# Dense aggregation phase of a two-block GNN kernel: node degrees by a Vector reduce and one matmul per column chunk, adjacency conversion run ahead, output normalisation interleaved with aggregation

A Trainium2 kernel in raw Bass, reviewed for correctness before it was run.

## The reference

~~~python
import numpy as np
import jax
import jax.numpy as jnp
def _softmax(x, axis=-1):
    return jax.nn.softmax(x, axis=axis)
def _gelu(x):
    return jax.nn.gelu(x, approximate=True)
def _silu(x):
    return jax.nn.silu(x)
def _sigmoid(x):
    return jax.nn.sigmoid(x)
def _layernorm(x, axis=-1, eps=1e-05):
    m = jnp.mean(x, axis=axis, keepdims=True)
    v = jnp.var(x, axis=axis, keepdims=True)
    return (x - m) / jnp.sqrt(v + eps)
def _scatter_add(tgt, idx, src, axis=0):
    return tgt.at[idx].add(src)
def _segment_sum(src, seg, n):
    return jax.ops.segment_sum(src, seg, n)
kernel_name = 'mk_gnn_resnorm_d2_gnn_r8_10e588'
def setup_inputs(seed: int=0):
    np.random.seed(seed)
    _w = jnp.asarray
    def _rec_inputs():
        import jax
        import jax.numpy as jnp
        _gk = jax.random.key(seed)
        x = -8.776e-05 + 1 * jax.random.normal(jax.random.fold_in(_gk, 1), (2500, 256), jnp.float32)
        _s = jax.random.randint(jax.random.fold_in(_gk, 2), (40000,), 0, 2500, jnp.int32)
        _d = jax.random.randint(jax.random.fold_in(_gk, 3), (40000,), 0, 2500, jnp.int32)
        _loop = jnp.arange(2500, dtype=jnp.int32)
        src = jnp.concatenate([_s, _d, _loop])
        dst = jnp.concatenate([_d, _s, _loop])
        _o = jnp.argsort(dst, stable=True)
        src = src[_o]
        dst = dst[_o]
        edge_type_8 = jax.random.randint(jax.random.fold_in(_gk, 13), (82500,), 0, 8, jnp.int32)
        edge_weight1 = jax.random.uniform(jax.random.fold_in(_gk, 14), (82500, 1), jnp.float32, 0.0, 0.999994)
        return (x, src, dst, edge_type_8, edge_weight1)
    x, src, dst, edge_type_8, edge_weight1 = _rec_inputs()
    def _L0_gnn_setup():
        import jax, jax.numpy as jnp
        import numpy as np
        N_NODES = 2500
        N_EDGES = 40000
        D = 256
        R = 8
        B = 8
        L = 2
        key = jax.random.key(seed)
        ks = jax.random.split(key, 8)
        feat = jax.random.normal(ks[0], (N_NODES, D), dtype=jnp.float32)
        norm = jax.random.uniform(ks[1], (N_EDGES, 1), dtype=jnp.float32)
        basis = jax.random.normal(ks[2], (L, B, D, D), dtype=jnp.float32) * 0.02
        coeff = jax.random.normal(ks[3], (L, R, B), dtype=jnp.float32)
        bias = jnp.zeros((L, D), dtype=jnp.float32)
        src = jax.random.randint(ks[4], (N_EDGES,), 0, N_NODES, dtype=jnp.int32)
        dst = jax.random.randint(ks[5], (N_EDGES,), 0, N_NODES, dtype=jnp.int32)
        etype = jax.random.randint(ks[6], (N_EDGES,), 0, R, dtype=jnp.int32)
        return {'feat': feat, 'norm': norm, 'basis': basis, 'coeff': coeff, 'bias': bias, 'src': src, 'dst': dst, 'etype': etype}
    _L0_gnn_all = _L0_gnn_setup()
    _L0_gnn_in = {k: v for k, v in _L0_gnn_all.items() if k in ('basis', 'coeff', 'bias')}
    del _L0_gnn_all
    def _L1_gnn_setup():
        import jax, jax.numpy as jnp
        import numpy as np
        N_NODES = 6250
        N_EDGES = 100000
        IN_CH = 256
        HID_CH = 256
        OUT_CH = 256
        N_LAYERS = 3
        key = jax.random.key(seed)
        ks = jax.random.split(key, 8)
        s_in = 1.0 / np.sqrt(IN_CH)
        s_h = 1.0 / np.sqrt(HID_CH)
        return {'x': jax.random.normal(ks[0], (N_NODES, IN_CH), dtype=jnp.float32), 'W_in': jax.random.normal(ks[1], (IN_CH, HID_CH), dtype=jnp.float32) * s_in, 'b_in': jnp.zeros((HID_CH,), dtype=jnp.float32), 'W_agg': jax.random.normal(ks[2], (N_LAYERS, HID_CH, HID_CH), dtype=jnp.float32) * s_h, 'W_self': jax.random.normal(ks[3], (N_LAYERS, HID_CH, HID_CH), dtype=jnp.float32) * s_h, 'b_hid': jnp.zeros((N_LAYERS, HID_CH), dtype=jnp.float32), 'W_out': jax.random.normal(ks[4], (HID_CH, OUT_CH), dtype=jnp.float32) * s_h, 'b_out': jnp.zeros((OUT_CH,), dtype=jnp.float32), 'edge_index': jax.random.randint(ks[5], (2, N_EDGES), 0, N_NODES, dtype=jnp.int64)}
    _L1_gnn_all = _L1_gnn_setup()
    _L1_gnn_in = {k: v for k, v in _L1_gnn_all.items() if k in ('W_in', 'b_in', 'W_agg', 'W_self', 'b_hid', 'W_out', 'b_out')}
    del _L1_gnn_all
    return {'x': x, 'src': src, 'dst': dst, 'edge_type_8': edge_type_8, 'edge_weight1': edge_weight1, 'L0_gnn_basis': _L0_gnn_in['basis'], 'L0_gnn_coeff': _L0_gnn_in['coeff'], 'L0_gnn_bias': _L0_gnn_in['bias'], 'L1_gnn_W_in': _L1_gnn_in['W_in'], 'L1_gnn_b_in': _L1_gnn_in['b_in'], 'L1_gnn_W_agg': _L1_gnn_in['W_agg'], 'L1_gnn_W_self': _L1_gnn_in['W_self'], 'L1_gnn_b_hid': _L1_gnn_in['b_hid'], 'L1_gnn_W_out': _L1_gnn_in['W_out'], 'L1_gnn_b_out': _L1_gnn_in['b_out']}
def reference(x, src, dst, edge_type_8, edge_weight1, L0_gnn_basis, L0_gnn_coeff, L0_gnn_bias, L1_gnn_W_in, L1_gnn_b_in, L1_gnn_W_agg, L1_gnn_W_self, L1_gnn_b_hid, L1_gnn_W_out, L1_gnn_b_out):
    import jax
    import jax.numpy as jnp
    def _L0_gnn_ref(feat, norm, basis, coeff, bias, src, dst, etype):
        import jax, jax.numpy as jnp
        import numpy as np
        N_NODES = 2500
        N_EDGES = 40000
        D = 256
        R = 8
        B = 8
        L = 2
        h = feat
        for l in range(L):
            W = jnp.einsum('rb,bio->rio', coeff[l], basis[l])
            all_h = jnp.einsum('ni,rio->rno', h, W)
            msg = all_h[etype, src] * norm
            agg = jax.ops.segment_sum(msg, dst, num_segments=N_NODES)
            h = agg + bias[l]
            if l < L - 1:
                h = jax.nn.relu(h)
        return h
    def _L1_gnn_ref(x, W_in, b_in, W_agg, W_self, b_hid, W_out, b_out, edge_index):
        import jax, jax.numpy as jnp
        import numpy as np
        N_NODES = 6250
        N_EDGES = 100000
        IN_CH = 256
        HID_CH = 256
        OUT_CH = 256
        N_LAYERS = 3
        n = x.shape[0]
        dst = edge_index[0]
        src = edge_index[1]
        n_layers = W_agg.shape[0]
        h = x @ W_in + b_in
        deg = jax.ops.segment_sum(jnp.ones_like(dst, dtype=h.dtype), dst, num_segments=n)
        deg = jnp.maximum(deg, 1.0)[:, None]
        for l in range(n_layers):
            agg = jax.ops.segment_sum(h[src], dst, num_segments=n) / deg
            h = jax.nn.relu(agg @ W_agg[l] + h @ W_self[l] + b_hid[l])
        return h @ W_out + b_out
    edge_index = jnp.stack([src, dst])
    x = _layernorm(x + _L0_gnn_ref(x, edge_weight1, L0_gnn_basis, L0_gnn_coeff, L0_gnn_bias, src, dst, edge_type_8), axis=-1)
    x = _layernorm(x + _L1_gnn_ref(x, L1_gnn_W_in, L1_gnn_b_in, L1_gnn_W_agg, L1_gnn_W_self, L1_gnn_b_hid, L1_gnn_W_out, L1_gnn_b_out, edge_index), axis=-1)
    return x
_drawn_inputs = setup_inputs
def setup_inputs(seed=0):
    import zlib
    import numpy as np
    out = dict(_drawn_inputs(seed))
    spreads = {'L0_gnn_bias': (0.0, 0.267),
     'L1_gnn_b_in': (0.0, 0.1),
     'L1_gnn_b_hid': (0.0, 0.1),
     'L1_gnn_b_out': (0.0, 0.1)}
    factors = {}
    for name, (base, spread) in spreads.items():
        noise = np.random.default_rng([zlib.crc32(name.encode()), seed]).standard_normal(out[name].shape)
        drawn = base * np.exp(spread * noise) if base else spread * noise
        out[name] = jnp.asarray(drawn.astype(out[name].dtype))
    for name, factor in factors.items():
        out[name] = (out[name] * factor).astype(out[name].dtype)
    return out
~~~

## The kernel before

This version passed the check below.

Parts that the change does not touch are left out, as marked.

~~~python
from contextlib import ExitStack
import concourse.bass as bass
from concourse import mybir
F32 = mybir.dt.float32
BF16 = mybir.dt.bfloat16
F32R = mybir.dt.float32r
U8 = mybir.dt.uint8
F16 = mybir.dt.float16
I32 = mybir.dt.int32
ALU = mybir.AluOpType
ACT = mybir.ActivationFunctionType
AX = mybir.AxisListType.X
RMAX = bass.bass_isa.ReduceOp.max
N = 2500
D = 256
E = 82500
R = 8
T = 645
LASTP = E - (T - 1) * 128
TA = 3
NA = 215
SW = 10
TW = SW * TA
NW = 22
ZC = 144
NB = 320
NS = 8 * NB
JB = 20
PB = 125
CH = 500
NC = 5
NG = 16
NSL = 8
AHEAD = 6
NR = 8
EPS = 1e-5
class Queues:
    def __init__(self, sems):
# ... lines 39 to 41 left out
        self.seen = {}
    def wait(self, eng, *events):
        for ev in events:
            if ev is None:
                continue
            sem, v = ev
            if self.seen.get((eng, sem), 0) < v:
                self.seen[(eng, sem)] = v
                self.ops[eng].append(lambda e, s=self.sems[sem], v=v: e.wait_ge(s, v))
    def op(self, eng, fn, *events, sig=True):
        self.wait(eng, *events)
        if not sig:
            self.ops[eng].append(fn)
            return None
        s = self.sems[eng]
        self.ops[eng].append(lambda e: fn(e).then_inc(s, 1))
        self.n[eng] = self.n.get(eng, 0) + 1
        return eng, self.n[eng]
    def dma(self, eng, fn, sem, *events):
        self.wait(eng, *events)
        s = self.sems[sem]
        self.ops[eng].append(lambda e: fn(e).then_inc(s, 16))
        self.n[sem] = self.n.get(sem, 0) + 16
        return sem, self.n[sem]
class Names:
    pass
class Relay:
    def __init__(self, sems):
        self.sems = sems
        self.top = []
        self.at = [self.top]
    def step(self, eng, fn):
        self.at[-1].append((eng, fn))
    def loop(self, name, count, fill):
# ... lines 76 to 82 left out
    def engines(self, body):
# ... lines 84 to 86 left out
        return got
    def emit(self, eng, e, body, after, v):
        for n, item in enumerate(body):
            nxt = self.first(body[n + 1]) if n + 1 < len(body) else after
# ... lines 91 to 111 left out
def general(relay, m):
# ... lines 113 to 179 left out
    def sage(l):
        def f():
# ... lines 182 to 189 left out
            dve(lambda e, v: e.tensor_tensor(m.y[0:PB, :], m.bank[3][0:PB, 0:256], m.brow4[0:PB, 1 + l, :], ALU.add))
            dve(lambda e, v: e.tensor_scalar(m.y, m.y, 0.0, None, ALU.max))
            sp(lambda e, v: e.dma_start(rows(m.H[l + 1], v), m.y[0:PB, :]))
        return f
    def last():
# ... lines 195 to 201 left out
        sp(lambda e, v: e.dma_start(rows(m.out, v), m.z[0:PB, :]))
    dve(lambda e, v: e.memset(m.onef, 1.0))
    dve(lambda e, v: e.tensor_copy(m.df, m.di))
    dve(lambda e, v: e.tensor_copy(m.sf, m.si))
# ... lines 206 to 209 left out
    for l, W in ((0, m.W1), (1, m.W2)):
        for r in range(R):
            for b in range(R):
                o = W[:, :, r * 256:(r + 1) * 256]
                c = m.cf[:, l * 64 + r * 8 + b:l * 64 + r * 8 + b + 1]
                i_ = m.bas[l][:, b, :, :]
                if b == 0:
                    dve(lambda e, v, o=o, c=c, i_=i_: e.tensor_scalar(o, i_, c, None, ALU.mult))
                else:
                    dve(lambda e, v, o=o, c=c, i_=i_: e.scalar_tensor_tensor(o, i_, c, o, ALU.mult, ALU.add))
    sp(lambda e, v: e.dma_start(m.brow, m.b_rows.to_broadcast([128, 4 * D])))
    dve(lambda e, v: e.memset(m.wone, 1.0))
# ... lines 222 to 225 left out
    def body():
        dve(lambda e, v: e.memset(m.base, 0.0))
        last()
    relay.loop("k", JB, body)
    dve(lambda e, v: e.memset(m.base, 0.0))
def program(nc, x, srcT, dstT, etT, wT, large, small, basis, coeff, bias, W_in, b_in, W_agg, W_self,
            b_rows, W_out, b_out, out):
    def dram(name, shape, dt=F32):
        return nc.dram_tensor(name, shape, dt, kind="Internal").ap()
# ... lines 235 to 238 left out
    H = [dram(f"H{i}_", (N, D)) for i in range(4)]
    with ExitStack() as ctx:
        def sb(n, s, d):
            return ctx.enter_context(nc.sbuf_tensor(n, s, d))
        names = (["pe", "act", "dve", "pool"] + [f"g{i}" for i in range(NG)]
                 + ["edge", "base", "wts", "bas0", "bas1", "aw", "h1", "x1", "xw0", "xw1", "ar", "k_pe", "k_act", "k_dve",
                    "k_pool", "k_sp", "k_end", "k_dma", "k_gather"] + [f"xs{i}" for i in range(4)] + [f"o{i}" for i in range(4)])
        sems = {n: ctx.enter_context(nc.semaphore("s_" + n)) for n in names}
        Q = Queues(sems)
        op, dma = Q.op, Q.dma
        size = {F32: 4, I32: 4, BF16: 2, F16: 2, U8: 1}
        def lay(reg, *items):
            off, got = 0, []
            for shape, dt in items:
                n = 1
                for s in shape:
                    n *= s
                nb = (n * size[dt] + 31) // 32 * 32
                assert off + nb <= reg.shape[1] * 4, (shape, off + nb)
                v = reg[:, off // 4:(off + nb) // 4]
                v = (v if dt == F32 else v.bitcast(dt))[:, 0:n]
                if len(shape) == 2:
                    v = v.rearrange("p (a b) -> p a b", b=shape[1])
                elif len(shape) == 3:
                    v = v.rearrange("p (a b c) -> p a b c", b=shape[1], c=shape[2])
                got.append(v)
                off += nb
            return got
        wts = sb("wts", [128, 8, 2, 256], F32)
        idn = sb("idn", [128, 128], F32)
        oner = sb("oner", [128, 128], F32R)
        iot = sb("iot", [128, 128], F32)
        iotN = sb("iotN", [128, NB], F16)
        ip = sb("ip", [128, 1], F32)
        eps = sb("eps", [128, 1], F32)
        zero = sb("zero", [128, 1], F32)
        b1 = sb("b1", [128, 256], F32)
        b2 = sb("b2", [128, 256], F32)
        bo = sb("bo", [128, 256], F32)
        bT = sb("bT", [128, 8], F32)
        cf = sb("cf", [128, 128], F32)
        c1 = sb("c1", [128, T], F32)
        bcol = sb("bcol", [128, T], F32)
        c2 = sb("c2", [128, T], F32)
        wgt = sb("wgt", [128, T], F32)
        di = sb("di", [128, T], I32)
        si = sb("si", [128, T], I32)
        ei = sb("ei", [128, T], I32)
        ba = sb("ba", [128, NW], F32)
        bai = sb("bai", [128, NW], I32)
        pd1 = sb("pd1", [128, NW], F32)
        ba2 = sb("ba2", [128, NA], F32)
# ... lines 291 to 296 left out
        sm = sb("sm", [128, 4, 4], F32)
        rdeg = sb("rdeg", [128, N], F32)
        hT = sb("hT", [128, 2, N], F32)
        RX = sb("RX", [128, 12800], F32)
        bas0, bas1, W1 = lay(RX, ((8, 2, 256), F32), ((8, 2, 256), F32), ((2, 2048), F32))
        bas = [bas0, bas1]
        A_sb = lay(RX, ((JB, N), U8))[0]
        df, sf, dl, aq = lay(hT[:, :, :].rearrange("p k n -> p (k n)"), *[((T,), F32)] * 4)
        with ExitStack() as inner:
            RY = inner.enter_context(nc.sbuf_tensor("RY", [128, 20480], F32))
        (W2, G, S, Zs, ZA, Pg, hw, h1w, xw, xT, Ew, Mr, Nr, Aw, Aw8, E2) = lay(
            RY, ((2, 2048), F32), ((NG, 256), F32), ((NSL, 128), F32), ((2, 256), F32), ((2, 16 * ZC), F32), ((2, 256), F32),
            ((2, 256), F32), ((2, 256), F32), ((2, 256), F32), ((2, 256), F32), ((2, 128), F32), ((NSL, 128), BF16),
            ((NSL, NB), BF16), ((4, NB), BF16), ((4, NB), U8), ((2, 128), BF16))
        ZA = ZA.rearrange("p s (q c) -> p s q c", c=ZC)
        hs = sb("hs", [128, JB, 2, 256], F32R)
        Ar = sb("Ar", [128, NR, CH], F32R)
        agT = sb("agT", [128, 2, 2, CH], F32)
        yb = sb("yb", [128, 4, 256], F32)
        ob = sb("ob", [128, 4, 256], F32)
        x1b = sb("x1b", [128, 4, 256], F32)
        bank = [ctx.enter_context(nc.psum_tensor(f"bank{i}", [128, 512], F32)) for i in range(8)]
        for t_, s_ in ((di, dstT), (ei, etT), (wgt, wT)):
            ld = dma("sp", lambda e, t_=t_, s_=s_: e.dma_start(t_[:, :], s_), "edge")
        dma("act", lambda e: e.dma_start(ba2i[:, :], small.to_broadcast([128, NA])), "base")
        dma("act", lambda e: e.dma_start(bai[:, :], large.to_broadcast([128, NW])), "base")
        ldb = dma("act", lambda e: e.dma_start(si[:, :], srcT), "base")
        dma("act", lambda e: e.dma_start(cf[:, :], coeff.to_broadcast([128, 128])), "bas0")
        ldbas = [dma("act", lambda e, l=l: e.dma_start(bas[l], basis[l].rearrange("b (k p) o -> p b k o", p=128)), f"bas{l}")
                 for l in range(2)]
        for i, w in enumerate([W_in, W_agg[0], W_self[0], W_agg[1], W_self[1], W_agg[2], W_self[2], W_out]):
            dma("sp", lambda e, i=i, w=w: e.dma_start(wts[:, i, :, :], w.rearrange("(k p) o -> p k o", p=128)), "wts")
        for t_, s_ in ((b1, bias[0:1, :]), (b2, bias[1:2, :]), (bo, b_out)):
            dma("sp", lambda e, t_=t_, s_=s_: e.dma_start(t_[:, :], s_.to_broadcast([128, 256])), "wts")
        ldw = dma("sp", lambda e: e.dma_start(bT[:, :], b_in), "wts")
        def iota(t_, n, step, mult):
            return op("pool", lambda e: e.iota(t_, pattern=[[step, n]], base=0, channel_multiplier=mult,
                                               allow_small_or_imprecise_dtypes=True))
        iota(ip[:, :], 1, 1, 1)
        iota(iot[:, :], 128, 1, 0)
        iot_done = iota(iotN[:, :], NB, 1, 0)
        def dve(fn, *ev):
            return op("dve", fn, *ev)
        dve(lambda e: e.memset(eps[:, :], EPS))
        zero_done = dve(lambda e: e.memset(zero[:, :], 0.0))
        idn_done = dve(lambda e: e.tensor_scalar(idn[:, :], iot[:, :], ip[:, 0:1], None, ALU.is_equal), iot_done)
        Q.wait("dve", ldb, ld)
        dve(lambda e: e.tensor_copy(ba[:, :], bai[:, :]))
        e1 = dve(lambda e: e.tensor_copy(ba2[:, :], ba2i[:, :]))
        df_done = dve(lambda e: e.tensor_copy(df, di[:, :]))
        dve(lambda e: e.tensor_scalar(ba[:, :], ba[:, :], float(N - 128), None, ALU.min), e1)
        ev = dve(lambda e: e.tensor_scalar(ba2[:, :], ba2[:, :], float(N - 16), None, ALU.min))
        dve(lambda e: e.memset(ba[:, 0:1], 0.0), ev)
        dve(lambda e: e.memset(ba[:, NW - 1:NW], float(N - 128)))
        dve(lambda e: e.memset(ba2[:, 0:1], 0.0))
        eb = dve(lambda e: e.memset(ba2[:, NA - 1:NA], float(N - 16)))
        nf = (NW - 1) * TW
        e1 = dve(lambda e: e.tensor_tensor(c1[:, :].rearrange("p (w t) -> p w t", t=TA), df.rearrange("p (w t) -> p w t", t=TA),
                                           ba2[:, :].unsqueeze(2).to_broadcast([128, NA, TA]), ALU.subtract), eb, df_done)
        dve(lambda e: e.tensor_tensor(dl[:, 0:nf].rearrange("p (w t) -> p w t", t=TW),
# ... lines 357 to 361 left out
        ev = dve(lambda e: e.tensor_tensor(aq[:, 0:T - 2], df[:, 2:T], df[:, 0:T - 2], ALU.subtract))
        c2_done = dve(lambda e: e.scalar_tensor_tensor(c2[:, :], ei[:, :], 16.0, c1[:, :], ALU.mult, ALU.add), e1)
        low = [(dl, 0), (c1[:, :], 0), (pd1[:, 1:NW], 0), (pd2[:, 1:NA], 0), (aq[:, 0:T - 2], 1)]
        high = [(dl, 127), (c1[:, :], 15), (pd1[:, 1:NW], 128), (pd2[:, 1:NA], 16)]
        for n, (s_, _) in enumerate(low):
            ev = dve(lambda e, n=n, s_=s_: e.tensor_reduce(chk[:, n:n + 1], s_, AX, ALU.min), ev)
        for n, (s_, _) in enumerate(high):
            ev = dve(lambda e, n=n, s_=s_: e.tensor_reduce(chk[:, 5 + n:6 + n], s_, AX, ALU.max))
        for n, (_, v) in enumerate(low):
            ev = dve(lambda e, n=n, v=v: e.tensor_scalar(chk[:, n:n + 1], chk[:, n:n + 1], -1.0, float(v), ALU.mult, ALU.add), ev)
        for n, (_, v) in enumerate(high):
            ev = dve(lambda e, n=n, v=v: e.tensor_scalar(chk[:, 5 + n:6 + n], chk[:, 5 + n:6 + n], float(-v), None, ALU.add))
        ev = dve(lambda e: e.tensor_reduce(chk[:, 9:10], chk[:, 0:9], AX, ALU.max), ev)
        ev = op("pool", lambda e: e.partition_all_reduce(chk[:, 10:11], chk[:, 9:10], 128, RMAX), ev)
        flag_done = dve(lambda e: e.tensor_scalar(flag[:, :], chk[:, 10:11], 0.0, None, ALU.is_le), ev)
        all_done = [("pe", 0), ("act", 0), ("pool", Q.n["pool"]), ("dve", Q.n["dve"]), ldw, ld, ldb, *ldbas]
        head = {k: len(v) for k, v in Q.ops.items()}
        m = Names()
# ... lines 380 to 382 left out
        m.wgt, m.di, m.si, m.ei = wgt[:, :], di[:, :], si[:, :], ei[:, :]
        m.ip, m.iot, m.idn, m.b1, m.b2, m.bo, m.W1, m.wts = ip[:, :], iot[:, :], idn, b1[:, :], b2[:, :], bo, W1, wts
        m.st, m.sm, m.eps, m.bank, m.cf, m.bas = st, sm, eps, bank, cf, bas
        (m.W2, m.G, m.S, m.acc, m.y, m.z, m.hT, m.hT2, m.wone, m.brow, m.dw, m.onef, m.ix, m.base, m.row, m.df, m.sf, m.t_,
         m.idx) = lay(RY, ((2, 2048), F32), ((256,), F32), ((128,), F32), ((257,), F32), ((256,), F32), ((256,), F32),
                      ((2, 128), F32), ((2, 128), F32), ((T,), F32), ((4 * D,), F32), ((2,), F32), ((1,), F32), ((1,), I32),
                      ((1,), F32), ((2048,), F32), ((T,), F32), ((T,), F32), ((T,), F32), ((T,), I32))
        m.brow4 = m.brow.rearrange("p (l c) -> p l c", c=D)
        relay = Relay(sems)
        general(relay, m)
        e1 = dve(lambda e: e.tensor_copy(ba2i[:, :], ba2[:, :]))
        ev = dve(lambda e: e.tensor_copy(bai[:, :], ba[:, :]))
        base_done = ev
        ns = (NW - 1) * SW
        dve(lambda e: e.tensor_tensor(off[:, 0:ns].rearrange("p (w t) -> p w t", t=SW),
                                      ba2i[:, 0:ns].rearrange("p (w t) -> p w t", t=SW),
                                      bai[:, 0:NW - 1].unsqueeze(2).to_broadcast([128, NW - 1, SW]), ALU.subtract), ev)
        off_done = dve(lambda e: e.tensor_tensor(off[:, ns:NA], ba2i[:, ns:NA], bai[:, NW - 1:NW].to_broadcast([128, NA - ns]),
                                                 ALU.subtract))
        part_done = dve(lambda e: e.tensor_scalar(ba2i[:, :], ba2[:, :], 8.0, None, ALU.mult), off_done)
        dve(lambda e: e.tensor_scalar(pd1[:, 1:NW], pd1[:, 1:NW], -1.0, ip[:, 0:1], ALU.mult, ALU.add))
        pd_done = dve(lambda e: e.tensor_scalar(pd2[:, 1:NA], pd2[:, 1:NA], -8.0, ip[:, 0:1], ALU.mult, ALU.add))
        dve(lambda e: e.tensor_scalar(oner[:, :], iot[:, :], 0.0, None, ALU.is_ge))
        chores = []
        marks = {}
        def relation_weights(l, W):
            for pair in range(4):
                last = [None, None]
                for b in range(8):
                    for q in range(2):
                        r = 2 * pair + q
                        def f(b=b, q=q, r=r, last=last):
                            o = W[:, :, r * 256:(r + 1) * 256]
                            c = cf[:, l * 64 + r * 8 + b:l * 64 + r * 8 + b + 1]
                            i_ = bas[l][:, b, :, :]
                            if b == 0:
                                last[q] = dve(lambda e: e.tensor_scalar(o, i_, c, None, ALU.mult), ldbas[l])
                            else:
                                last[q] = dve(lambda e: e.scalar_tensor_tensor(o, i_, c, o, ALU.mult, ALU.add), last[q])
                            marks["W", l] = last[q]
                        chores.append(f)
        def adjacency_codes():
            box = [None]
            def add(fn):
                def f():
                    box[0] = dve(fn, box[0])
                    marks["codes"] = box[0]
                chores.append(f)
            add(lambda e: e.tensor_copy(sf, si[:, :]))
            add(lambda e: e.tensor_scalar(aq, sf, float(NB), None, ALU.is_ge))
            for q in range(2, 8):
                add(lambda e, q=q: e.scalar_tensor_tensor(aq, sf, float(NB * q), aq, ALU.is_ge, ALU.add))
            add(lambda e: e.scalar_tensor_tensor(c1[:, :], c1[:, :], 8.0, aq, ALU.mult, ALU.add))
            add(lambda e: e.scalar_tensor_tensor(bcol[:, :], aq, float(-NB), sf, ALU.mult, ALU.add))
# ... lines 437 to 444 left out
        def free(key):
            return fr.get(key, [])
        def edge_rows(t):
            return 128 if t < T - 1 else LASTP
        def base_reg(e, ap, top):
            return e.value_load(ap, min_val=0, max_val=top)
        hot_at, hot_n = {}, [0]
        def adjacency_tile(t):
            w, i = divmod(t, TA)
            sl = t % NSL
            b = bank[6 + w % 2]
            K = edge_rows(t)
            while hot_n[0] < min(T, t + 3):
                u = hot_n[0]
                hot_n[0] += 1
                us = u % NSL
                op("dve", lambda e, u=u, us=us: e.tensor_scalar(Mr[:, us, :], iotN[:, 0:128], c1[:, u:u + 1], None, ALU.is_equal),
                   marks["codes"], *free(("m", us)))
                hot_at[u] = op("dve", lambda e, u=u, us=us: e.tensor_scalar(Nr[:, us, :], iotN[:, :], bcol[:, u:u + 1], None,
                                                                            ALU.is_equal))
            ev = hot_at[t]
            ev = op("pe", lambda e: e.matmul(b[:, 0:NB], Mr[0:K, sl, :], Nr[0:K, sl, :], start=(i == 0),
                                             stop=(w == 0 and i == TA - 1)),
                    ev, *(free(("qa", w % 2)) if i == 0 else []))
            fr["m", sl] = [ev]
            if i == 0 and w > 0:
                marks["e2"] = op("dve", lambda e: e.tensor_scalar(E2[:, w % 2, :], iot[:, :], pd2[:, w:w + 1], None, ALU.is_equal),
                                 pd_done, *free(("e2", w % 2)))
            if i == TA - 1:
                if w > 0:
                    ev = op("pe", lambda e: e.matmul(b[:, 0:NB], E2[:, w % 2, :], Aw[:, (w - 1) % 4, :], start=False, stop=True),
                            marks["e2"], aw_at[w - 1])
                    fr["e2", w % 2] = [ev]
                    fr["aw", (w - 1) % 4] = [ev]
                op("act", lambda e: e.copy(Aw[:, w % 4, :], b[:, 0:NB]), ev, *free(("aw", w % 4)))
                aw_at[w] = ("act", Q.n["act"])
                ev = op("act", lambda e: e.copy(Aw8[:, w % 4, :], b[:, 0:NB]), *free(("aw8", w % 4)))
                fr["qa", w % 2] = [ev]
                def send(e):
                    r = base_reg(e, ba2i[0:1, w:w + 1], 8 * (N - 16))
                    return e.dma_start(Adw[bass.ds(r, 128), :], Aw8[:, w % 4, :])
                wrote["aw"] = dma("sp", send, "aw", ev, wrote["aw"], part_done)
                fr["aw8", w % 4] = [wrote["aw"]]
        def spread(y, rows, s, ready):
            ev = op("dve", lambda e: e.bn_stats(st[0:rows, s, :], y), ready)
            ev = op("dve", lambda e: e.bn_aggr(sm[0:rows, s, 0:2], st[0:rows, s, :]), ev)
            return op("act", lambda e: e.activation(sm[0:rows, s, 2:3], sm[0:rows, s, 1:2], ACT.Sqrt, bias=eps[0:rows, 0:1]), ev)
        def scale(y, o, rows, s, ready, *before):
            ev = op("dve", lambda e: e.reciprocal(sm[0:rows, s, 3:4], sm[0:rows, s, 2:3]), ready)
            return op("dve", lambda e: e.tensor_scalar(o, y, sm[0:rows, s, 0:1], sm[0:rows, s, 3:4], ALU.subtract, ALU.mult),
# ... lines 495 to 516 left out
        def second_post(g):
# ... lines 518 to 532 left out
            def b():
                Q.wait("pe", box["x1"], *free("tr"))
                for k in range(2):
                    ev = op("pe", lambda e, k=k: e.transpose(bank[1][:, k * 128:(k + 1) * 128], h1w[:, s, k * 128:(k + 1) * 128],
# ... lines 537 to 540 left out
            def c():
                Q.wait("pe", fr["tr"][0])
                for mo in range(2):
                    for k in range(2):
# ... lines 545 to 558 left out
        def apply(layer, g):
            W = (W1, W2)[layer]
            s = g % 2
            def part(n):
                def f():
                    if n == 0:
                        Q.wait("pe", z_at[layer, g], marks["W", layer], *free("p"))
                    for q in range(2 * n, 2 * n + 2):
                        k, r = divmod(q, 8)
# ... lines 568 to 594 left out
        def relational(layer, table, ready, extra):
            todo, sel_at, sel_n = {}, {}, [0]
            Q.wait("pool", ready)
            for t in range(T):
                w, i = divmod(t, TA)
# ... lines 600 to 603 left out
                K = edge_rows(t)
# ... lines 605 to 609 left out
                ge = dma("pool", lambda e, sl=sl, t=t, K=K: e.indirect_dma_start(
                    G[0:K, sl, :], None, table, bass.IndirectOffsetOnAxis(ap=si[0:K, t:t + 1], axis=0)),
                    f"g{sl}", *free(("g", sl)))
                while sel_n[0] < min(T, t + AHEAD):
                    u = sel_n[0]
                    sel_n[0] += 1
                    us = (n - t + u) % NSL
                    sel_at[u] = op("dve", lambda e, us=us, u=u: e.tensor_scalar(S[:, us, :], iot[:, :], c2[:, u:u + 1], wgt[:, u:u + 1],
                                                                                ALU.is_equal, ALU.mult), c2_done, *free(("s", us)))
                se = sel_at[t]
                ev = op("pe", lambda e, sl=sl, ss=ss, i=i, K=K, zb=zb: e.matmul(
                    bank[2 + zb][:, 0:256], S[0:K, ss, :], G[0:K, sl, :], start=(i == 0), stop=(i == TA - 1)),
                    ge, se, *(free(("z", zb)) if i == 0 else []))
                fr["g", sl] = fr["s", ss] = [ev]
                if i == TA - 1:
                    ev = op("act", lambda e, zb=zb: e.copy(Zs[:, zb, :], bank[2 + zb][:, 0:256]), ev, *free(("zs", zb)))
                    fr["z", zb] = [ev]
                    def turn(w=w, g=g, zb=zb, ev=ev, wi=wi):
                        Q.wait("pe", ev, idn_done, *free(("zt", zb)))
                        for k in range(2):
                            e2 = op("pe", lambda e, k=k: e.transpose(bank[4 + zb][:, k * 128:(k + 1) * 128],
                                                                     Zs[:, zb, k * 128:(k + 1) * 128], idn[:, :]), sig=(k == 1))
                        fr["zs", zb] = [e2]
                        def add(e):
                            r = base_reg(e, off[0:1, w:w + 1], 127)
                            o = ZA[:, g % 2, :, bass.ds(r, 16)]
                            return e.tensor_tensor(o, o, bank[4 + zb][:, 0:256].rearrange("p (q c) -> p q c", c=16), ALU.add)
                        z_at[layer, g] = op("dve", add, e2, marks["za", g] if wi == 0 else z_at[layer, g], off_done)
                        fr["zt", zb] = [z_at[layer, g]]
                    todo.setdefault(t + 2, []).append(turn)
                    if wi == SW - 1 or t == T - 1:
                        start, by = (41, 1) if layer == 0 and g == 0 else (t + 4, 2 if g < NW - 2 else 1)
                        post = first_post(g) if layer == 0 else second_post(g)
                        for k, f in enumerate(apply(layer, g) + [lambda: None] + post):
                            todo.setdefault(start + by * k, []).append(f)
# ... lines 645 to 651 left out
        def extra(layer, t):
            n = layer * T + t
            if layer == 0:
                for _ in range(min(len(chores), 1 + (t % 3 != 0) if t < 40 else 1 - t % 2)):
                    chores.pop(0)()
            while state["a"] < T and n >= 90 + state["a"] * 1.7:
                adjacency_tile(state["a"])
                state["a"] += 1
            if n > 1195 and n % 4 == 0 and state["load"] < JB:
                j = state["load"]
                state["load"] += 1
                marks["A"] = dma("act", lambda e: e.dma_start(A_sb[0:PB, j, :], Ad[j * PB:(j + 1) * PB, 0:N]), "ar",
                                 wrote["aw"], marks["W", 1], *free("W1"))
        relational(0, x, ldb, extra)
        assert not chores
# ... lines 667 to 669 left out
        relational(1, H1, wrote["h1"], extra)
        assert state["a"] == T and state["load"] == JB
        over = [(k, Q.n[k]) for k in ("pe", "act", "dve")] + [wrote["x1"], wrote["aw"]]
        over_pool = list(over)
        bf = {}
        def bfree(b):
            return [bf[b]] if b in bf else []
        hs_read = [None]
        hs_at = [None] * JB
        h_at = [marks["h0"]] * NC
        rd = [None] * NC
        ar_read = [None] * NR
        cnt = {"nm": 0, "ar": 0}
        def node_major(j):
            b = (6, 7, 2, 3)[cnt["nm"] % 4]
            cnt["nm"] += 1
            Q.wait("pe", h_at[j // 4], *bfree(b))
            for k in range(2):
                ev = op("pe", lambda e, k=k: e.transpose(bank[b][0:PB, k * 128:(k + 1) * 128], hT[:, k, j * PB:(j + 1) * PB],
                                                         idn[:, :]), sig=(k == 1))
            ev = op("act", lambda e: e.copy(hs[0:PB, j, 0, :], bank[b][0:PB, 0:256]), ev, hs_read[0], *over)
            ev = op("dve", lambda e: e.tensor_tensor(hs[0:PB, j, 1, :], bank[b][0:PB, 0:256], hs[0:PB, j, 0, :].bitcast(F32),
                                                     ALU.subtract), ev, hs_read[0], *over)
            bf[b] = ev
            hs_at[j] = ev
        def aggregate(l, c, before=None):
            s = c % 2
            bs = [2 * s, 2 * s + 1]
            for b in bs:
                Q.wait("pe", *bfree(b))
            if l == 0:
                Q.wait("pe", *bfree(4))
            for j in range(JB):
                if before:
                    before(j)
                sl = cnt["ar"] % NR
                eng = ("dve", "act")[cnt["ar"] % 2]
                cnt["ar"] += 1
                i_ = A_sb[0:PB, j, c * CH:(c + 1) * CH]
                o = Ar[0:PB, sl, :]
                if eng == "act":
                    ev = op("act", lambda e, o=o, i_=i_: e.copy(o, i_), ar_read[sl], marks["A"], *over)
                else:
                    ev = op("dve", lambda e, o=o, i_=i_: e.tensor_copy(o, i_), ar_read[sl], marks["A"], *over)
                Q.wait("pe", ev, hs_at[j])
                for mo in range(2):
                    for q in range(2):
                        ev = op("pe", lambda e, mo=mo, q=q, j=j, o=o: e.matmul(
                            bank[bs[mo]][:, 0:CH], hs[0:PB, j, q, mo * 128:(mo + 1) * 128], o,
                            start=(j == 0 and q == 0), stop=(j == JB - 1 and q == 1)), sig=(mo == 1 and q == 1))
                if l == 0:
                    ev = op("pe", lambda e, j=j, o=o: e.matmul(bank[4][:, 0:CH], oner[0:PB, :], o, start=(j == 0), stop=(j == JB - 1)))
                ar_read[sl] = ev
            hs_read[0] = ev
            rc = rdeg[:, c * CH:(c + 1) * CH]
            if l == 0:
                e1 = op("dve", lambda e: e.tensor_scalar(rc, bank[4][:, 0:CH], 1.0, None, ALU.max), ev)
                bf[4] = e1
                rd[c] = op("dve", lambda e: e.reciprocal(rc, rc), e1)
            for mo in range(2):
                ev = op("dve", lambda e, mo=mo: e.tensor_tensor(agT[:, s, mo, :], bank[bs[mo]][:, 0:CH], rc, ALU.mult),
                        ev if mo == 0 else None, rd[c], fr.get(("ag", s)), *over)
                bf[bs[mo]] = ev
            return ev
        def combine(l, c, ready):
            s = c % 2
            for mo in range(2):
                b = 4 + mo
                Q.wait("pe", *bfree(b), ready, h_at[c])
                for k in range(4):
                    w_ = wts[:, 2 + 2 * l - k // 2, k % 2, mo * 128:(mo + 1) * 128]
                    r_ = hT[:, k % 2, c * CH:(c + 1) * CH] if k < 2 else agT[:, s, k % 2, :]
                    ev = op("pe", lambda e, b=b, w_=w_, r_=r_, k=k: e.matmul(bank[b][:, 0:CH], w_, r_, start=(k == 0), stop=(k == 3)),
                            sig=(k == 3))
            fr["ag", s] = ev
            for mo in range(2):
                b = 4 + mo
                ev2 = op("act", lambda e, b=b, mo=mo: e.activation(hT[:, mo, c * CH:(c + 1) * CH], bank[b][:, 0:CH], ACT.Relu,
                                                                   bias=bT[:, 2 + 2 * l + mo:3 + 2 * l + mo]), ev)
                bf[b] = ev2
            h_at[c] = ev2
        lx = {}
        xr = [None] * 4
        o_free = [None] * 4
        def load_x1(j):
            lx[j] = dma("sp", lambda e: e.dma_start(x1b[0:PB, j % 4, :], X1[j * PB:(j + 1) * PB, :]), f"xs{j % 4}", xr[j % 4], *over)
        def output(j):
            s = j % 4
            b = 6 + j % 2
            Q.wait("pe", h_at[j // 4], *bfree(b))
            for k in range(2):
                ev = op("pe", lambda e, k=k: e.matmul(bank[b][0:PB, 0:256], hT[:, k, j * PB:(j + 1) * PB], wts[:, 7, k, :],
                                                      start=(k == 0), stop=(k == 1)), sig=(k == 1))
            y, o = yb[0:PB, s, :], ob[0:PB, s, :]
            ev = op("dve", lambda e: e.tensor_tensor(y, bank[b][0:PB, 0:256], bo[0:PB, :], ALU.add), ev)
            bf[b] = ev
            ev = op("dve", lambda e: e.tensor_tensor(y, y, x1b[0:PB, s, :], ALU.add), ev, lx[j])
            xr[s] = ev
            if j + 4 < JB:
                load_x1(j + 4)
            ev = scale(y, o, PB, s, spread(y, PB, s, ev), o_free[s])
            o_free[s] = dma("sp", lambda e: e.dma_start(out[j * PB:(j + 1) * PB, :], o), f"o{s}", ev)
        for j in range(4):
            load_x1(j)
        for l in range(3):
            made = [0]
            def lookahead(j):
                while made[0] < min(JB, j + 4):
                    node_major(made[0])
                    made[0] += 1
            if l > 0:
                made[0] = early
            ag = {}
            for c in range(NC):
                ag[c] = aggregate(l, c, lookahead if c == 0 else None)
                if c > 0:
                    combine(l, c - 1, ag[c - 1])
                if l == 2 and c > 1:
                    for j in range(4 * (c - 2), 4 * (c - 1)):
                        output(j)
            early = 0
            if l < 2:
                while early < 8:
                    node_major(early)
                    early += 1
            combine(l, NC - 1, ag[NC - 1])
            if l < 2:
                while early < 14:
                    node_major(early)
                    early += 1
        for j in range(12, JB):
            output(j)
        Q.wait("sp", *o_free)
        block = ctx.enter_context(nc.Block())
        def run(eng, e):
            for f in Q.ops[eng][:head[eng]]:
                f(e)
            e.wait_ge(sems["dve"], flag_done[1])
            fast = e.value_load(flag[0:1, 0:1], min_val=0, max_val=1)
            with e.If(fast):
                for f in Q.ops[eng][head[eng]:]:
                    f(e)
            with e.Else():
                if eng == "dve":
                    for name, n in all_done:
                        if n:
                            e.wait_ge(sems[name], n)
                    e.sem_inc(sems["k_" + relay.first(relay.top[0])], 1)
                relay.emit(eng, e, relay.top, None, {})
        @block.tensor
        def _(e):
            run("pe", e)
        @block.scalar
        def _(e):
            run("act", e)
        @block.vector
        def _(e):
# ... lines 827 to 833 left out
def kernel(x, src, dst, edge_type_8, edge_weight1, L0_gnn_basis, L0_gnn_coeff, L0_gnn_bias, L1_gnn_W_in, L1_gnn_b_in,
# ... lines 835 to 866 left out
    h = {k: nc.dram_tensor("in_" + k, v.shape, mb.dt.from_np(v.dtype), kind="ExternalInput").ap() for k, v in arrays.items()}
    o = nc.dram_tensor("out", (N, D), mb.dt.float32, kind="ExternalOutput").ap()
# ... lines 869 to 873 left out
~~~

## The change

The three-layer dense aggregation spends a TensorE matmul per adjacency tile in layer 0 only to count degrees. This version sums the uint8 adjacency over its 20 row blocks with one VectorE `tensor_reduce` per chunk, then adds the partitions with a single fp32 ones matmul. The uint8-to-fp32r conversions of adjacency tiles now run up to seven tiles ahead through the eight `Ar` slots, across chunk and layer boundaries. The final output work is split into `output` and `output_end` and spread over the last layer's aggregation, so TensorE is not held up behind it.

~~~diff
--- before.py
+++ after.py
@@ -265,9 +265,9 @@
                 off += nb
             return got
         wts = sb("wts", [128, 8, 2, 256], F32)
         idn = sb("idn", [128, 128], F32)
-        oner = sb("oner", [128, 128], F32R)
+        onef = sb("onef", [128, 128], F32)
         iot = sb("iot", [128, 128], F32)
         iotN = sb("iotN", [128, NB], F16)
         ip = sb("ip", [128, 1], F32)
         eps = sb("eps", [128, 1], F32)
@@ -314,8 +314,9 @@
         agT = sb("agT", [128, 2, 2, CH], F32)
         yb = sb("yb", [128, 4, 256], F32)
         ob = sb("ob", [128, 4, 256], F32)
         x1b = sb("x1b", [128, 4, 256], F32)
+        dsum = sb("dsum", [128, 2, CH], F32)
         bank = [ctx.enter_context(nc.psum_tensor(f"bank{i}", [128, 512], F32)) for i in range(8)]
         for t_, s_ in ((di, dstT), (ei, etT), (wgt, wT)):
             ld = dma("sp", lambda e, t_=t_, s_=s_: e.dma_start(t_[:, :], s_), "edge")
         dma("act", lambda e: e.dma_start(ba2i[:, :], small.to_broadcast([128, NA])), "base")
@@ -401,9 +402,9 @@
                                                  ALU.subtract))
         part_done = dve(lambda e: e.tensor_scalar(ba2i[:, :], ba2[:, :], 8.0, None, ALU.mult), off_done)
         dve(lambda e: e.tensor_scalar(pd1[:, 1:NW], pd1[:, 1:NW], -1.0, ip[:, 0:1], ALU.mult, ALU.add))
         pd_done = dve(lambda e: e.tensor_scalar(pd2[:, 1:NA], pd2[:, 1:NA], -8.0, ip[:, 0:1], ALU.mult, ALU.add))
-        dve(lambda e: e.tensor_scalar(oner[:, :], iot[:, :], 0.0, None, ALU.is_ge))
+        dve(lambda e: e.memset(onef[:, :], 1.0))
         chores = []
         marks = {}
         def relation_weights(l, W):
             for pair in range(4):
@@ -691,42 +692,54 @@
             ev = op("dve", lambda e: e.tensor_tensor(hs[0:PB, j, 1, :], bank[b][0:PB, 0:256], hs[0:PB, j, 0, :].bitcast(F32),
                                                      ALU.subtract), ev, hs_read[0], *over)
             bf[b] = ev
             hs_at[j] = ev
-        def aggregate(l, c, before=None):
+        ar_at = {}
+        def convert(n):
+            l, q = divmod(n, NC * JB)
+            c, j = divmod(q, JB)
+            sl = n % NR
+            i_ = A_sb[0:PB, j, c * CH:(c + 1) * CH]
+            o = Ar[0:PB, sl, :]
+            if l == 0 or n % 2:
+                ar_at[n] = op("act", lambda e: e.copy(o, i_), ar_read[sl], marks["A"], *over)
+            else:
+                ar_at[n] = op("dve", lambda e: e.tensor_copy(o, i_), ar_read[sl], marks["A"], *over)
+        def degree(c):
+            s = c % 2
+            a = A_sb[0:PB, :, c * CH:(c + 1) * CH].rearrange("p j n -> p n j")
+            ev = op("dve", lambda e: e.tensor_reduce(dsum[0:PB, s, :], a, AX, ALU.add), marks["A"], fr.get(("ds", s)), *over)
+            ev = op("pe", lambda e: e.matmul(bank[5][:, 0:CH], onef[0:PB, :], dsum[0:PB, s, :], start=True, stop=True),
+                    ev, *bfree(5))
+            fr["ds", s] = ev
+            rc = rdeg[:, c * CH:(c + 1) * CH]
+            ev = op("dve", lambda e: e.tensor_scalar(rc, bank[5][:, 0:CH], 1.0, None, ALU.max), ev)
+            bf[5] = ev
+            rd[c] = op("dve", lambda e: e.reciprocal(rc, rc), ev)
+        def aggregate(l, c, beside):
             s = c % 2
             bs = [2 * s, 2 * s + 1]
             for b in bs:
                 Q.wait("pe", *bfree(b))
-            if l == 0:
-                Q.wait("pe", *bfree(4))
             for j in range(JB):
-                if before:
-                    before(j)
-                sl = cnt["ar"] % NR
-                eng = ("dve", "act")[cnt["ar"] % 2]
-                cnt["ar"] += 1
-                i_ = A_sb[0:PB, j, c * CH:(c + 1) * CH]
-                o = Ar[0:PB, sl, :]
-                if eng == "act":
-                    ev = op("act", lambda e, o=o, i_=i_: e.copy(o, i_), ar_read[sl], marks["A"], *over)
-                else:
-                    ev = op("dve", lambda e, o=o, i_=i_: e.tensor_copy(o, i_), ar_read[sl], marks["A"], *over)
-                Q.wait("pe", ev, hs_at[j])
+                n = (l * NC + c) * JB + j
+                while cnt["ar"] < min(3 * NC * JB, n + 7):
+                    convert(cnt["ar"])
+                    cnt["ar"] += 1
+                beside(j)
+                Q.wait("pe", ar_at[n], hs_at[j])
+                o = Ar[0:PB, n % NR, :]
                 for mo in range(2):
                     for q in range(2):
                         ev = op("pe", lambda e, mo=mo, q=q, j=j, o=o: e.matmul(
                             bank[bs[mo]][:, 0:CH], hs[0:PB, j, q, mo * 128:(mo + 1) * 128], o,
                             start=(j == 0 and q == 0), stop=(j == JB - 1 and q == 1)), sig=(mo == 1 and q == 1))
-                if l == 0:
-                    ev = op("pe", lambda e, j=j, o=o: e.matmul(bank[4][:, 0:CH], oner[0:PB, :], o, start=(j == 0), stop=(j == JB - 1)))
-                ar_read[sl] = ev
+                ar_read[n % NR] = ev
+            while cnt["ar"] < min(3 * NC * JB, n + 8):
+                convert(cnt["ar"])
+                cnt["ar"] += 1
             hs_read[0] = ev
             rc = rdeg[:, c * CH:(c + 1) * CH]
-            if l == 0:
-                e1 = op("dve", lambda e: e.tensor_scalar(rc, bank[4][:, 0:CH], 1.0, None, ALU.max), ev)
-                bf[4] = e1
-                rd[c] = op("dve", lambda e: e.reciprocal(rc, rc), e1)
             for mo in range(2):
                 ev = op("dve", lambda e, mo=mo: e.tensor_tensor(agT[:, s, mo, :], bank[bs[mo]][:, 0:CH], rc, ALU.mult),
                         ev if mo == 0 else None, rd[c], fr.get(("ag", s)), *over)
                 bf[bs[mo]] = ev
@@ -766,28 +779,37 @@
             ev = op("dve", lambda e: e.tensor_tensor(y, y, x1b[0:PB, s, :], ALU.add), ev, lx[j])
             xr[s] = ev
             if j + 4 < JB:
                 load_x1(j + 4)
-            ev = scale(y, o, PB, s, spread(y, PB, s, ev), o_free[s])
+            std[j] = spread(y, PB, s, ev)
+        std = {}
+        def output_end(j):
+            s = j % 4
+            y, o = yb[0:PB, s, :], ob[0:PB, s, :]
+            ev = scale(y, o, PB, s, std[j], o_free[s])
             o_free[s] = dma("sp", lambda e: e.dma_start(out[j * PB:(j + 1) * PB, :], o), f"o{s}", ev)
         for j in range(4):
             load_x1(j)
+        early = 0
         for l in range(3):
-            made = [0]
-            def lookahead(j):
-                while made[0] < min(JB, j + 4):
-                    node_major(made[0])
-                    made[0] += 1
-            if l > 0:
-                made[0] = early
+            made = [early]
             ag = {}
             for c in range(NC):
-                ag[c] = aggregate(l, c, lookahead if c == 0 else None)
+                def beside(j, l=l, c=c):
+                    if c == 0:
+                        while made[0] < min(JB, j + 4):
+                            node_major(made[0])
+                            made[0] += 1
+                    if l == 0 and j == (12 if c == 0 else 2):
+                        degree(c)
+                    if l == 2 and c > 1:
+                        if j % 5 == 1:
+                            output(4 * (c - 2) + j // 5)
+                        if j % 5 == 4:
+                            output_end(4 * (c - 2) + j // 5)
+                ag[c] = aggregate(l, c, beside)
                 if c > 0:
                     combine(l, c - 1, ag[c - 1])
-                if l == 2 and c > 1:
-                    for j in range(4 * (c - 2), 4 * (c - 1)):
-                        output(j)
             early = 0
             if l < 2:
                 while early < 8:
                     node_major(early)
@@ -798,8 +820,11 @@
                     node_major(early)
                     early += 1
         for j in range(12, JB):
             output(j)
+            if j > 12:
+                output_end(j - 1)
+        output_end(JB - 1)
         Q.wait("sp", *o_free)
         block = ctx.enter_context(nc.Block())
         def run(eng, e):
             for f in Q.ops[eng][:head[eng]]:
~~~

## The check

The check is the build for the chip, then a run in the instruction-level simulator with its race detector on. The run must end, and the outputs must be finite and agree with the reference within bounds. The ways it can end:

A. it passes
B. a data race: two accesses to the same memory (SBUF, PSUM or DRAM) that nothing orders, a PSUM bank conflict among them
C. a semaphore race: a wait that different increments can meet, or an increment or clear that is not ordered with a wait and can change what the wait sees
D. deadlock or hang: instructions wait on each other for ever, whether the build finds the cycle, the simulator stops, or the run times out
E. NaN or inf turns up in an output or on the way
F. wrong values: finite, but they differ from the reference by more than the check allows
G. a read of memory that was never written or still holds another tile's data, or an access out of bounds
H. the build refuses the kernel: no space, an operand or instruction that the hardware rules do not allow, or a check of the builder such as low-precision accumulation
I. the chip stops the program with an error

## The review, before the run

**Space.** `RY` takes 20480·4 = 81920 bytes per partition and is released before `hs`, `Ar`, `agT`, `yb`, `ob` and `x1b` are allocated. Those take 40960 + 16000 + 8000 + 3·4096 = 77248. `dsum` adds 2·500·4 = 4000, giving 81248, so the peak does not grow. `onef` is the same size as `oner`.

**Aliasing of `dsum`.** Its bytes 77248..81248 lie over the ends of the `RY` layout: the tail of `Aw`, then `Aw8` and `E2`. Their users are ACT, DVE, PE and the `Adw` store. `over` holds the pe, act and dve counts and `wrote["aw"]`, and the reduce that writes `dsum` waits on `*over`. Safe.

**`Ar` ring.** At tile n the loop converts up to n+6. Slot (n+6)%8 was last read by matmul n-2, already traced, so `ar_read[sl]` holds the right event. The trailing loop goes up to n+7, whose slot was read by n-1. The next `aggregate` starts at n+1 and finds its bound n+8 already met. The total is capped at 300.

At the change from layer 0 (all ACT) to layer 1 (alternating engines), tile 100 on DVE waits for matmul 92, which itself waited for ACT's conversion. Safe.

**Hangs.** Every wait names an event returned earlier in the trace, and each engine queue is a subsequence of that trace. A cycle needs a wait on a later event, and there is none. On ACT, `convert(8)` waits for matmul 0, whose `hs_at[0]` work was queued at j=0, before it.

**Bank 5.** `degree(c)` waits on `*bfree(5)`, the event of ACT's last read in `combine(0, c-2)`. It then sets `bf[5]` to the DVE read, and `combine(0, c-1)` waits on that. For c=0 no `bf` entry exists, but the matmul waits on the reduce, which waited on `over`.

Banks 0/1 or 2/3 keep open groups meanwhile. By the Trainium skill's PSUM page, a starting matmul clears written bits only in its own bank and quadrants, so those sums survive. Bank 4 no longer has a degree entry, but the first `combine` waits on `ag[0]`, which is after `over`.

**Degree values.** The view `"p j n -> p n j"` has shape [125, 500, 20], with steps 1 and 2500 bytes. AX reduces the 20 row blocks into an fp32 [125, 500]. The ones matmul contracts 125 partitions into [128, 500], within one bank. Small integer counts are exact in fp32. `dsum` is fully written before it is read, and `fr["ds", s]` guards its reuse two chunks later.

The `onef` memset is an earlier DVE instruction covered by the reduce event. `rd[c]` is set at j=12 or j=2, before the tail of the same `aggregate` uses it. The tail's `ev` is still the last matmul because `convert` writes only `ar_at`.

**Output split.** In layer 2, chunk c≥2 emits `output` at j=1, 6, 11, 16 and `output_end` at j=4, 9, 14, 19, covering rows 4(c-2)..4(c-2)+3. `combine(2, c-2)` is traced before `aggregate(2, c)`, so `h_at[c-2]` is the final layer's event.

The tail emits 12..19, with each end one step later and a last `output_end(JB - 1)`. All 20 blocks are finished exactly once. Slot s of `yb`, `sm` and `st` is reused four blocks later, always after its end; `ob` waits on `o_free[s]`, `x1b` on `xr[s]`. `std` is bound before the first call.

**`hs` and early transposes.** `made = [early]` with `early = 0` initially reproduces the old starts of 0, 14 and 14. `hs_read[0]` is still set after each chunk. The PE stream up to the first transposes is unchanged.

**Build.** Lambdas in `convert`, `degree` and `output_end` capture per-call locals. The reduction output is fp32, and fp32 matmuls of width 500 already exist in `combine`.

**Least trust.** The strided uint8 `tensor_reduce` is the only new operand form. It has two free dimensions, an fp32 result and a reduced last axis, and no rule shown forbids it.

Chances: A 93%, B 2%, C 0.5%, D 0.5%, E 0.5%, F 1%, G 0.5%, H 1.5%, I 0.5%.

Forecast: A.

## The result

The version passed the check.

## Why

No earlier try and no run with a part left out is shown. The explanation below is read from the code; the pass only agrees with it.

**`Ar` ring.** Before tile n's matmuls, `while cnt["ar"] < min(3 * NC * JB, n + 7)` converts up to tile n+6. Its slot was last read for tile n-2, so `ar_read[sl]` already holds that reader. The trailing loop reaches n+7 after `ar_read[n % NR] = ev`, and that slot's reader was n-1.

The count is shared across chunks and layers, so no tile is converted twice. A bound of n+9 in the first loop would have converted tile 8 at n=0 with `ar_read[0]` still `None`. Nothing would then have held it behind tile 0's matmuls. Not run.

**Engine change at layer 1.** Tile 100 goes to VectorE, onto slot 4, which ScalarE filled for tile 92. The wait on tile 92's matmul orders both that matmul's read and the earlier ScalarE write, since that matmul waited for it.

**Bank 5.** Degree and `combine` now share it.
- For c=0 there is no entry, but the matmul waits on the reduce, which waited on `*over`.
- For c=1 the entry is degree(0)'s VectorE read.
- For c≥2 it is the ScalarE read in `combine(0, c-2)`.

Then `bf[5] = ev` makes `combine(0, c-1)` wait for the VectorE read of the degree sums. Without that line, the newest VectorE event that `combine` waits for is `ag[c-1]`, which is older than degree(c). PE could then restart the bank under the read. Not run.

**Open sums beside it.** While degree(c) runs, the chunk's sums are open in banks 0/1 or 2/3. Its `start=True` matmul writes bank 5 only. The Trainium skill's PSUM page says a first matmul clears written bits only in its own bank and quadrants.

**Degree numbers.** The view `"p j n -> p n j"` makes the last axis the 20 row blocks. The reduce gives [125, 500] in fp32, and one ones-matmul adds the 125 partitions. Counts stay small integers, exact in fp32. The `onef` memset precedes the reduce on VectorE, so the matmul's wait on the reduce's count covers it.

`degree(c)` is traced at j=12 or j=2, before the tail that multiplies by `rc`. Traced after that tail, the multiply would have read `rdeg` unwritten. Not run.

**Space.** `RY` holds 81920 bytes. The tensors allocated over it came to 77248, and `dsum` adds 4000, giving 81248. `dsum` lies over old `Aw`, `Aw8` and `E2` bytes. Their users are in `over`, which holds the pe, act and dve counts and `wrote["aw"]`.

**Output split.** `output` at j%5 of 1 and `output_end` at j%5 of 4 put each block's end before the next block's start in the trace. In the tail, block j ends one block later. Slots are reused every four blocks, and the first VectorE add of `output(j + 4)` waits for a matmul that waited on `bf[b]`, the first VectorE add of `output(j + 2)`, which comes after `output_end(j)`, so `yb`, `st` and `sm` are never overwritten early. `o_free[s]` and `xr[s]` still guard `ob` and `x1b`.

**Not settled.** The result does not say which branch of `e.If(fast)` ran. Everything changed in the aggregation belongs to the fast branch. If the flag was 0, the pass says little about it at run time. Whether the change saves time is not shown either.

## On a chip

The pass leaves open how the chip reads the uint8 reduce, whose last axis steps 2500 bytes. The code shows the stride, and the Trainium skill's SBUF page says each access that crosses to a new 16-byte line pays a penalty, so it bears on speed. Nothing shown gives a chip run of this operand form.

## The review in hindsight

The review forecast a pass, and it was right. The deciding step was counting the `Ar` ring: slot of n+6 read by n-2, slot of n+7 by n-1, and the next `aggregate` finding its bound already met. The allocation sum of 81248 against 81920 and the bank 5 hand-over closed the next two risks.

One step was loose. "the event of ACT's last read in `combine(0, c-2)`" fits only c≥2. The review then treats c=0 and skips c=1, where `bf[5]` holds degree(0)'s own VectorE read. That case is safe too, by `bf[5] = ev`.

It also did not mention that the changed code sits behind `e.If(fast)`, so a pass alone need not have exercised it.

## What to carry to other kernels

When work is run ahead through a ring, compare the furthest tile started with the newest reader already recorded for its slot, at the first trip, at the tail and where the engine changes. When a result moves to a PSUM bank that another step uses, list the holder for each trip separately and check that both sides record their last read. When a tensor is added over released memory, add up the bytes and find which old users its first writer waits for.
